# A change to a kernel

A Trainium2 kernel in raw Bass. Each change is traced through the code before it is run; then its result is given, and at the end why.

## The inputs

From the reference program:

~~~python
kernel_name = 'mk_adj_resnorm_d4_adj_256_d163e9'
~~~

The reference program's inputs, by name, type and shape:

~~~text
x: float32 [128, 64, 256]
adj: float32 [64, 64]
L0_gnn_W1: float32 [256, 128]
L0_gnn_b1: float32 [128]
L0_gnn_W2: float32 [128, 256]
L0_gnn_b2: float32 [256]
L1_gnn_Wg0: float32 [256, 256]
L1_gnn_bg0: float32 [256]
L1_gnn_Wg1: float32 [256, 256]
L1_gnn_bg1: float32 [256]
L1_gnn_Wih: float32 [4, 1024, 256]
L1_gnn_Whh: float32 [4, 1024, 256]
L1_gnn_bih: float32 [4, 1024]
L1_gnn_bhh: float32 [4, 1024]
L2_gnn_W1: float32 [512, 256]
L2_gnn_b1: float32 [512]
L2_gnn_g1: float32 [512]
L2_gnn_be1: float32 [512]
L2_gnn_W2: float32 [256, 512]
L2_gnn_b2: float32 [256]
L2_gnn_g2: float32 [256]
L2_gnn_be2: float32 [256]
L3_gnn_Wq: float32 [256, 128]
L3_gnn_bq: float32 [128]
L3_gnn_Wk: float32 [256, 128]
L3_gnn_bk: float32 [128]
L3_gnn_Wv: float32 [256, 128]
L3_gnn_bv: float32 [128]
L3_gnn_Wo: float32 [128, 256]
L3_gnn_bo: float32 [256]
L3_gnn_alpha: float32 []
L3_gnn_gamma: float32 []
~~~

## The kernel

This version passes the check below. Parts that the changes do not touch are left out, as marked.

~~~python
from collections import namedtuple
from contextlib import ExitStack
import concourse.bass as bass
import numpy as np
from concourse import mybir
F32, F32R = mybir.dt.float32, mybir.dt.float32r
ALU = mybir.AluOpType
ACT = mybir.ActivationFunctionType
AX_X = mybir.AxisListType.X
NODES = 64
LEAF = 16
LEAVES = NODES // LEAF
FIRST_SWEEPS = 2 * LEAF
MORE_SWEEPS = (LEAF, 27 * LEAF)
FIRST_NEWTON = 9
MORE_NEWTON = 20
EPS = 2.0 ** -24
TINY = 1e-33
BATCH, WIDTH = 128, 256
TOKENS = BATCH * NODES
TILE = 128
TILES = 4
GROUP = TILE * TILES
GROUPS = TOKENS // GROUP
KD = WIDTH // 128
HID0 = 128
HID2 = 512
FC2 = HID2 // 128
HEAD = 128
SKIPS = 4
NORM_EPS = 1e-5
MASKED = -1e9
def tables():
    r = np.arange(128)
    m, n = np.meshgrid(np.arange(NODES), np.arange(NODES), indexing="ij")
    k16 = np.arange(LEAF)
    cuts = [[LEAF - 1, 3 * LEAF - 1], [2 * LEAF - 1]]
    def merge_rows(level, off):
        width = 2 * LEAF << level
        return np.array([[row == cuts[level][lane // width] + off for lane in range(NODES)] for row in range(NODES)])
    every = {
        "ident": r[:, None] == r[None, :],
        "ident2": r[:, None] % NODES == np.arange(NODES)[None, :],
        "ones": np.ones((128, 128)),
        "step": np.tile(np.arange(128) > 63, (128, 1)),
        "spike": np.tile(np.arange(128) == 63, (128, 1)),
# ... lines 47 to 52 stand in the diff
        "cut": np.isin(np.arange(NODES), [LEAF - 1, 2 * LEAF - 1, 3 * LEAF - 1])[:, None],
        "cutnext": np.isin(np.arange(NODES), [LEAF, 2 * LEAF, 3 * LEAF])[:, None],
        "half": m // (2 * LEAF) == n // (2 * LEAF),
        "fold": np.arange(NODES)[:, None] % (2 * LEAF) == np.arange(2 * LEAF)[None, :],
        "pair": np.arange(NODES)[:, None] // LEAF % 2 == np.arange(2 * LEAF)[None, :] // LEAF,
        "last0": merge_rows(0, 0), "first0": merge_rows(0, 1),
        "last1": merge_rows(1, 0), "first1": merge_rows(1, 1),
    }
    at, parts, where = 0, [], {}
    for name, a in every.items():
        full = np.zeros((128, a.shape[1]), np.float32)
        full[:a.shape[0]] = a
        where[name] = (at, a.shape[0], a.shape[1])
        at += a.shape[1]
        parts.append(full)
    return np.concatenate(parts, 1), where
class Stage(ExitStack):
    def __init__(self, nc):
        super().__init__()
        self.nc, self.semaphores = nc, []
    def semaphore(self, name):
        self.semaphores.append(self.enter_context(self.nc.semaphore(name)))
        return self.semaphores[-1]
    def __exit__(self, *raised):
        if self.semaphores and not raised[0]:
            numbers = sorted(sem.num for sem in self.semaphores)
            starts = [n for n in numbers if n - 1 not in numbers]
            ends = [n + 1 for n in numbers if n + 1 not in numbers]
            with self.nc.Block() as block:
                @block.gpsimd
                def _(pool):
                    for start, end in zip(starts, ends):
                        pool.sem_clear(range(start, end))
        return super().__exit__(*raised)
def magnitude(dve, out, x):
    return dve.scalar_tensor_tensor(out, x, -1.0, x, ALU.mult, ALU.max)
class Count:
    def __init__(self):
        self.n = 0
    def one(self):
        self.n += 1
        return 1
def tridiagonalise(nc, ctx, t, sym, qT, ps, diag, sub, sup, load):
    N, STEPS, SPAN = NODES, NODES - 2, 8
    def sb(name, shape):
        return ctx.enter_context(nc.sbuf_tensor("td_" + name, shape, F32))
    def sem(name):
        return ctx.semaphore("td_" + name)
    rows = [sb(f"row{i}", [N, N]) for i in range(2)]
    mixed, own_n, minus_S = (sb(name, [N, N]) for name in ("mixed", "own_n", "minus_S"))
    turned = [sb(f"turned{i}", [N, N]) for i in range(2)]
    junk = [sb(f"junk{i}", [N, N]) for i in range(4)]
    names = ("norm2", "r_col", "half_sign", "signed2", "norm", "inv", "signed", "prod", "m", "inv_m", "inv_head", "tail2",
             "no_tail", "b", "beta", "b_beta", "uy", "factor", "u_col", "b_u", "b_p", "pu", "b_pu", "x")
    wide = {name: sb("c_" + name, [N, STEPS]) for name in names}
    ident, ones = t["ident"][0:N, 0:N], t["ones"][0:N, 0:1]
# ... lines 109 to 124 stand in the diff
        @block.vector
        def _(dve):
            tt, ts, stt, ttr = dve.tensor_tensor, dve.tensor_scalar, dve.scalar_tensor_tensor, dve.tensor_tensor_reduce
            done = Count()
            chain = [chains[-1]]
            count = {}
            def mark(*made):
                count[made] = done.n + 1
                return done.one()
            def after(*made):
                dve.wait_ge(chain[0], max(count[m] for m in made))
            def minus_update(i):
                e = i + 1
                dve.wait_ge(b_u_ready, i + 1)
                stt(minus_S[:, e:], p[i % 2][:, e:], col("b_u", i), sym[:, e:], ALU.mult,
                    ALU.subtract).then_inc(chain[0], mark("minus_S", i))
# ... lines 141 to 164 stand in the diff
                stt(col("x", i), col("b_u", i), col("b_pu", i), col("b_p", i), ALU.mult,
                    ALU.subtract).then_inc(chain[0], mark("x", i))
            def signed(i):
                dve.wait_ge(norm_ready, i + 1)
# ... lines 169 to 174 stand in the diff
                after(("signed2", i))
                tt(col("prod", i), col("signed2", i), col("inv", i), ALU.mult).then_inc(chain[0], mark("prod", i))
            def update(i):
                after(("x", i), ("minus_S", i))
                stt(sym[:, i + 1:], rows[i % 2][:, i + 1:], col("x", i), minus_S[:, i + 1:], ALU.mult,
                    ALU.subtract).then_inc(s_ready, 1)
            def m(i):
                after(("prod", i))
                tt(col("m", i), col("prod", i), col("signed", i), ALU.add).then_inc(m_ready, 1)
            def scalars(i):
                r, e = rows[i % 2], i + 1
                head = r[:, e:e + 1]
                dve.wait_ge(m_ready, i + 1)
                tt(head, col("m", i), head, ALU.add).then_inc(chain[0], mark("head", i))
                dve.wait_ge(no_tail_ready, i + 1)
                dve.reciprocal(col("inv_m", i), col("m", i)).then_inc(chain[0], mark("inv_m", i))
                after(("head", i))
                dve.reciprocal(col("inv_head", i), head).then_inc(chain[0], mark("inv_head", i))
                after(("inv_m", i))
                stt(col("b", i), col("tail2", i), 0.0, col("inv_m", i), ALU.is_gt,
                    ALU.mult).then_inc(chain[0], mark("b", i))
                dve.wait_ge(y_ready, i + 1)
                ttr(junk[2][:, e:], y[i % 2][:, e:], r[:, e:], 1.0, 0.0, ALU.mult, ALU.add,
                    col("uy", i)).then_inc(chain[0], mark("uy", i))
                after(("b", i), ("inv_head", i))
                tt(col("beta", i), col("b", i), col("inv_head", i), ALU.mult).then_inc(beta_ready, 1)
            def mix(i):
                e = i + 1
                dve.wait_ge(beta_ready, i + 1)
                tt(col("b_beta", i), col("b", i), col("beta", i), ALU.mult).then_inc(chain[0], mark("b_beta", i))
                if e < STEPS:
                    dve.wait_ge(own_n_ready, i + 1)
                    stt(mixed[:, e + 1:], y[i % 2][:, e + 1:], col("b", i), own_n[:, e + 1:], ALU.mult,
                        ALU.subtract).then_inc(chain[0], mark("mixed", i))
# ... lines 209 to 215 stand in the diff
                if i:
                    row(i)
                    b_pu(i - 1)
                    minus_update(i - 1)
# ... lines 220 to 226 stand in the diff
                m(i)
                scalars(i)
                mix(i)
                if i % SPAN == 0:
                    dve.wait_ge(chain[0], done.n)
                    chain[0], done.n = chains[i // SPAN], 0
                    count = dict.fromkeys(count, 0)
                pu(i)
            last = STEPS - 1
            after(("factor", last))
            b_pu(last)
            minus_update(last)
            x(last)
            update(last)
            dve.wait_ge(s_ready, STEPS + 1)
            ttr(junk[0][:, :], sym[:, :], ident, 1.0, 0.0, ALU.mult, ALU.add, diag).then_inc(chain[0], done.one())
            ttr(junk[1][:, :], sym[:, :], t["sup"][:, :], 1.0, 0.0, ALU.mult, ALU.add, sup).then_inc(begun, 1)
            dve.wait_ge(first_ready, 2)
            dve.tensor_copy(sub, own[0][:, 0:1]).then_inc(chain[0], done.one())
            dve.wait_ge(chain[0], done.n)
        @block.scalar
        def _(act):
            act.activation(warm[:, :], ones, ACT.Sqrt).then_inc(warm_ready, 1)
            act.wait_ge(warm_ready, 1)
            def turn(i):
                act.wait_ge(tq_ready, i + 1)
                act.wait_ge(b_u_ready, i + 1)
                if i >= 2:
                    act.wait_ge(q_ready, i - 1)
                act.activation(turned[i % 2][:, :], tq[i % 2], ACT.Copy, scale=col("b_u", i)).then_inc(turned_ready, 1)
            for i in range(STEPS):
# ... lines 258 to 267 stand in the diff
                act.wait_ge(m_ready, i + 1)
                act.activation(col("u_col", i), ident[:, e:e + 1], ACT.Identity, bias=col("r_col", i),
                               scale=col("m", i)).then_inc(u_ready, 1)
                if e < STEPS:
                    act.wait_ge(no_tail_ready, i + 1)
                    act.wait_ge(own_ready, i + 1)
                    act.activation(own_n[:, e + 1:], own[i % 2][:, e + 1:], ACT.Copy,
                                   scale=col("no_tail", i)).then_inc(own_n_ready, 1)
                act.wait_ge(u_ready, i + 1)
                act.wait_ge(beta_ready, i + 1)
# ... lines 278 to 284 stand in the diff
            def turn(i):
                if i:
                    pe.wait_ge(q_ready, i)
                else:
                    pe.wait_ge(begun, 1)
                pe.matmul(tq[i % 2], col("u_col", i).to_broadcast([N, N]), qT[:, :], start=True,
# ... lines 291 to 296 stand in the diff
                          stop=True).then_inc(y_ready, 1)
                if i + 1 < STEPS:
                    pe.matmul(own[i % 2], ident[:, e:e + 1].to_broadcast([N, N]), sym[:, :], start=True,
                              stop=True).then_inc(own_ready, 1)
                pe.wait_ge(u_ready, i + 1)
                pe.matmul(p[i % 2], col("u_col", i).to_broadcast([N, N]), sym[:, :], start=True,
                          stop=True).then_inc(p_ready, 1)
                pe.matmul(p_col[i % 2], sym[:, :], col("u_col", i), start=True, stop=True).then_inc(p_col_ready, 1)
                turn(i)
            pe.wait_ge(begun, 2)
            pe.matmul(own[0][:, 0:1], t["sup"][:, :], sup, start=True, stop=True).then_inc(first_ready, 1)
        @block.sync
        def _(sp):
            load(sp)
        @block.gpsimd
        def _(pool):
            for i in range(STEPS):
                pool.wait_ge(turned_ready, i + 1)
                pool.tensor_tensor(qT[:, :], qT[:, :], turned[i % 2][:, :], ALU.subtract).then_inc(q_ready, 1)
            pool.wait_ge(q_ready, STEPS)
def split_leaves(nc, ctx, t, ps, diag, sub, sup, leaf):
    def sb(name, shape):
        return ctx.enter_context(nc.sbuf_tensor("lf_" + name, shape, F32))
    N = NODES
    chain, cols_ready, rows_ready = (ctx.semaphore("lf_" + s)
                                     for s in ("chain", "cols_ready", "rows_ready"))
    col = sb("col", [N, 12])
    absub, abssup, most, unscale, tmp, d_cut = (col[:, i:i + 1] for i in range(6))
    absrows = sb("absrows", [N, 3, N])
    rows = ps[0:N, 0, 0:3 * N].rearrange("p (a n) -> p a n", a=3)
    cutrows = ps[0:N, 1, 0:2 * N].rearrange("p (a n) -> p a n", a=2)
    masked = sb("masked", [N, 2, N])
    natural = sb("natural", [N, 2, LEAF])
    ends = sb("ends", [N, 4])
    blend = sb("blend", [N, 3, LEAF])
    with nc.Block() as block:
        @block.vector
        def _(dve):
            done = Count()
            magnitude(dve, absub, sub).then_inc(chain, done.one())
            magnitude(dve, abssup, sup).then_inc(chain, done.one())
            dve.wait_ge(chain, done.n)
            magnitude(dve, tmp, diag).then_inc(chain, done.one())
            dve.wait_ge(chain, done.n)
            dve.tensor_tensor(d_cut, tmp, abssup, ALU.max).then_inc(chain, done.one())
            dve.wait_ge(chain, done.n)
            dve.tensor_copy(leaf["start"], d_cut).then_inc(cols_ready, 1)
            dve.wait_ge(rows_ready, 1)
            dve.tensor_reduce(most, rows[:, 0, :], AX_X, ALU.max).then_inc(chain, done.one())
            dve.wait_ge(chain, done.n)
            dve.tensor_copy(leaf["norm"], most).then_inc(chain, done.one())
            dve.reciprocal(unscale, most).then_inc(chain, done.one())
            dve.wait_ge(chain, done.n)
            for c in (diag, sub, sup, absub, abssup):
                dve.tensor_scalar(c, c, unscale, None, ALU.mult).then_inc(chain, done.one())
            dve.wait_ge(chain, done.n)
            dve.tensor_scalar(tmp, abssup, t["cut"][:, :], diag, ALU.mult, ALU.subtract).then_inc(chain, done.one())
            dve.wait_ge(chain, done.n)
            dve.tensor_scalar(d_cut, absub, t["cutnext"][:, :], tmp, ALU.mult, ALU.add).then_inc(chain, done.one())
            dve.tensor_scalar(leaf["sign"], sub, 0.0, 2.0, ALU.is_ge, ALU.mult).then_inc(chain, done.one())
            dve.tensor_scalar(leaf["twice"], abssup, 2.0, None, ALU.mult).then_inc(chain, done.one())
            dve.wait_ge(chain, done.n)
            dve.tensor_scalar(leaf["sign"], leaf["sign"], -1.0, None, ALU.add).then_inc(chain, done.one())
# ... lines 360 to 374 left out
            dve.tensor_scalar(leaf["turn"], leaf["qr"], 2.0, -1.0, ALU.mult, ALU.add).then_inc(chain, done.one())
# ... lines 376 to 402 left out
        def _(pe):
            ident = t["ident"][0:N, 0:N]
            pe.wait_ge(cols_ready, 1)
            pe.matmul(rows[:, 0, :], leaf["start"].to_broadcast([N, N]), ident, start=True,
                      stop=True).then_inc(rows_ready, 1)
            pe.wait_ge(cols_ready, 2)
            pe.matmul(cutrows[:, 0, :], leaf["start"].to_broadcast([N, N]), ident, start=True, stop=True)
            pe.matmul(cutrows[:, 1, :], sup.to_broadcast([N, N]), ident, start=True, stop=True).then_inc(rows_ready, 1)
def sweep_leaves(nc, ctx, t, ps, leaf, x, big, w1, landed):
    N, L, n1, SPAN, BASE = NODES, LEAF, LEAF - 1, 4, 2
    def sb(name, *shape):
        return ctx.enter_context(nc.sbuf_tensor("sw_" + name, [N, *shape], F32))
    def sem(name):
        return ctx.semaphore("sw_" + name)
    d, z = leaf["d"], leaf["z"]
    names = ("ee", "es", "H2", "s4", "R", "dd", "thr", "ns", "pre", "hs", "hsR", "nv", "node", "eb", "dm1", "dm", "dnn", "ad1",
             "dxx", "ndx", "pp", "N2", "rY", "ppn", "ppx", "GX", "G", "x1", "tst", "nm", "eem", "eY", "up", "down",
             "q", "xx", "junk", "zp", "q1", "zero", "flip")
# ... lines 421 to 434 left out
    one = sb("one", 2)
# ... lines 436 to 442 left out
    begun, loop_chain, *after_round = (sem(s) for s in ("begun", "loop", *(f"round{i}" for i in range(len(MORE_SWEEPS)))))
# ... lines 444 to 455 left out
    with nc.Block() as block:
        @block.vector
        def _(dve):
            tt, ts, stt, scan = dve.tensor_tensor, dve.tensor_scalar, dve.scalar_tensor_tensor, dve.tensor_tensor_scan
            done = Count()
            chain = [begun]
            count = {}
            def mark(made):
                count[made] = done.n + 1
                return done.one()
# ... lines 466 to 470 left out
            def after(*made):
                reach(chain[0], max(count[m] for m in made))
# ... lines 473 to 478 left out
            def begin():
# ... lines 480 to 491 left out
                ts(E["junk"], leaf["e"][:, 0:n1], leaf["unit"], None, ALU.mult).then_inc(c, done.one())
                ts(E["xx"], leaf["e"][:, 0:n1], 0.0, 2.0, ALU.is_ge, ALU.mult).then_inc(c, done.one())
                dve.wait_ge(c, done.n)
                tt(E["ee"], E["junk"], E["junk"], ALU.mult).then_inc(c, mark("ee"))
                ts(E["es"], E["xx"], -1.0, None, ALU.add).then_inc(c, mark("es"))
                stt(E["dd"], d[:, 0:n1], EPS * EPS, d[:, 1:L], ALU.mult, ALU.mult).then_inc(c, done.one())
                tt(SH[1][:, 2, :], d[:, 0:n1], d[:, 1:L], ALU.subtract).then_inc(c, mark("H"))
# ... lines 499 to 501 left out
            def sweep(turn, before, following, last=None):
# ... lines 503 to 515 left out
                ts(E["hs"], SH[turn % 2][:, 2, :], 0.0, 0.5, ALU.is_ge, ALU.subtract).then_inc(chain[0], mark("hs"))
# ... lines 517 to 539 left out
                dve.tensor_tensor_reduce(E["junk"], st[:, 1:L], E["nv"], 1.0, 0.0, ALU.mult, ALU.add,
# ... lines 541 to 572 left out
                stt(V["ndx"], st[:, 0:L], nsig, V["dxx"], ALU.mult, ALU.subtract).then_inc(chain[0], mark("ndx"))
# ... lines 574 to 595 left out
                ts(sg[:, :], Pp[:, :], 0.0, 0.5, ALU.is_ge, ALU.subtract).then_inc(sg_ready, 1)
# ... lines 597 to 626 left out
                tt(d, V["G"], V["x1"], ALU.subtract).then_inc(chain[0], mark("d"))
# ... lines 628 to 637 left out
                tt(SH[following % 2][:, 2, :], d[:, 0:n1], d[:, 1:L], ALU.subtract).then_inc(chain[0], mark("H"))
# ... lines 639 to 660 left out
            def flips():
                next_chain(after_round[-1])
                dve.wait_ge(pool_done, 1)
                ts(E["junk"], SA[:, 2, :], leaf["turn"], 0.0, ALU.mult, ALU.is_ge).then_inc(chain[0], mark("right"))
# ... lines 665 to 667 left out
                stt(E["nv"], SA[:, 1, :], 0.0, E["junk"], ALU.is_ge, ALU.is_equal).then_inc(chain[0], mark("same"))
# ... lines 669 to 679 left out
            dve.wait_ge(begun, done.n)
# ... lines 681 to 705 left out
        def _(act):
# ... lines 707 to 709 left out
            def sweep(turn, before):
# ... lines 711 to 715 left out
                act.activation(V["dm"], V["dm1"], ACT.Identity, bias=1.0, scale=1.0).then_inc(dm_ready, 1)
                act.wait_ge(neb_ready, turn)
                act.activation(E["eb"], C1[:, 1, 1, BASE + 2:BASE + 1 + L], ACT.Copy, scale=-1.0).then_inc(eb_ready, 1)
# ... lines 719 to 722 left out
            def move_turned(g):
# ... lines 724 to 726 left out
                act.activation(xT[:, :, :], XT, ACT.Copy).then_inc(xt_moved, 1)
            def move_product(g):
                act.wait_ge(xw_ready, g + 1)
                act.activation(big[:, 0, g * GROUP:(g + 1) * GROUP], XW, ACT.Copy).then_inc(xw_moved, 1)
# ... lines 731 to 748 left out
        def _(pool):
# ... lines 750 to 755 left out
            def sweep(turn, before):
# ... lines 757 to 790 left out
                if before:
                    reach(q1_ready, before)
                    tt(z, V["q1"], CZ[:, 1, 1:L + 1], ALU.subtract).then_inc(z_ready, 1)
# ... lines 794 to 796 left out
            def turn_z(turn):
# ... lines 798 to 808 left out
                tt(z, V["q1"], CZ[:, 1, 1:L + 1], ALU.subtract).then_inc(z_ready, 1)
# ... lines 810 to 836 left out
        def _(pe):
            landed(pe)
            for g in range(GROUPS):
                if g:
                    pe.wait_ge(xt_moved, g)
                for k in range(KD):
                    for i in range(TILES):
                        mm = pe.transpose(XT[:, k, i * TILE:(i + 1) * TILE],
                                          x[:, g * TILES + i, k * 128:(k + 1) * 128], t["ident"][:, :])
# ... lines 846 to 857 left out
class Merge:
    def __init__(self, nc, ctx, t, ps, leaf, level):
# ... lines 860 to 862 left out
        self.own = t["fold"] if level == 0 else t["ident"][0:NODES, 0:NODES]
        wide = [NODES, self.width]
        (self.d, self.rel0, self.dd, self.right, self.z, self.zz2, self.inact, self.act, self.nearest, self.zz,
         self.guarded, self.rel, self.t1, self.p, self.zp, self.junk, self.za, self.zs, self.vec) = (
# ... lines 867 to 871 left out
        one = sb("one", [NODES, len(names) + FIRST_NEWTON])
# ... lines 873 to 877 left out
        (self.chain, self.loop, self.d_ready, self.z_ready, self.nact_ready, self.moving_ready, self.total_ready,
         self.vec_ready, self.n2_ready, self.vt_ready, self.vt_moved, self.root_ready, self.prod_ready) = (
            ctx.semaphore(f"mg{level}_" + s) for s in (
# ... lines 881 to 885 left out
        self.done = Count()
def join_leaves(nc, ctx, t, ps, leaf, lam, qT, m, splits, landed):
    N = NODES
# ... lines 889 to 893 left out
    def sem(name):
        return ctx.semaphore("jl_" + name)
# ... lines 896 to 902 left out
    junk = sb("junk", [N, N])
# ... lines 904 to 913 left out
    with nc.Block() as block:
        @block.vector
        def _(dve):
            tt, ts, stt, ttr = (dve.tensor_tensor, dve.tensor_scalar, dve.scalar_tensor_tensor,
# ... lines 918 to 924 left out
            def poles(g, lam):
# ... lines 926 to 929 left out
                ts(g.rel0[:, :], g.D, lam, None, ALU.subtract).then_inc(chain, done.one())
# ... lines 931 to 941 left out
            def interval(g, lam, rho, rho2):
# ... lines 943 to 950 left out
                ttr(g.junk[:, :], g.zz2[:, :], g.own[:, :], 1.0, 0.0, ALU.mult, ALU.add,
# ... lines 952 to 1002 left out
                ttr(g.zp[:, :], g.p[:, :], g.zz[:, :], 1.0, 0.0, ALU.mult, ALU.add, s["a"]).then_inc(chain, done.one())
                dve.wait_ge(chain, done.n)
                ttr(g.junk[:, :], g.zp[:, :], g.p[:, :], 1.0, 0.0, ALU.mult, ALU.add, s["b"]).then_inc(chain, done.one())
# ... lines 1006 to 1017 left out
                ts(g.rel[:, :], g.guarded[:, :], s["shift"], s["actc"], ALU.subtract, ALU.mult).then_inc(chain, done.one())
# ... lines 1019 to 1023 left out
                ts(g.keep[:, :], t["ident"][0:N, 0:N], s["nact"], None, ALU.mult).then_inc(g.nact_ready, 1)
                tt(s["org"], s["shift"], lam, ALU.add).then_inc(chain, done.one())
                dve.wait_ge(chain, done.n)
            def newton(g, u, u_next, chain, done):
# ... lines 1028 to 1032 left out
                ttr(g.zp[:, :], g.p[:, :], g.zz[:, :], 1.0, 0.0, ALU.mult, ALU.add, s["a"]).then_inc(chain, done.one())
                dve.wait_ge(chain, done.n)
                ttr(g.junk[:, :], g.zp[:, :], g.p[:, :], 1.0, 0.0, ALU.mult, ALU.add, s["b"]).then_inc(chain, done.one())
# ... lines 1036 to 1061 left out
            def vectors(g, u):
# ... lines 1063 to 1069 left out
                ttr(g.junk[:, :], g.vec[:, :], g.vec[:, :], 1.0, 0.0, ALU.mult, ALU.add,
# ... lines 1071 to 1092 left out
            ttr(junk[:, 0:LEAF], leaf["d"], t["unit"][:, :], 1.0, 0.0, ALU.mult, ALU.add,
# ... lines 1094 to 1113 left out
            ttr(junk[:, :], M0.PROD, coupleT[:, :], 1.0, 0.0, ALU.mult, ALU.add,
# ... lines 1115 to 1130 left out
            for rows in halves:
                dve.tensor_copy(m["spread"][rows, rows], U[rows, :]).then_inc(u_moved, 1)
# ... lines 1133 to 1135 left out
        def _(act):
            def root(g):
                act.wait_ge(g.vt_ready, 1)
                act.activation(g.vT[:, :], g.VT, ACT.Copy).then_inc(g.vt_moved, 1)
                act.wait_ge(g.n2_ready, 1)
                act.activation(g.s["nn"], g.s["n2b"], ACT.Sqrt).then_inc(g.root_ready, 1)
            for half in range(2):
                act.activation(twin[:, half, :], t["ident"][0:N, 0:N], ACT.Copy).then_inc(twin_ready, 1)
            act.wait_ge(zct_ready, 1)
            act.activation(zcT[:, :], ZCT, ACT.Copy).then_inc(zct_moved, 1)
            act.activation(minus[:, :], t["ident"][:, :], ACT.Copy, scale=-1.0).then_inc(minus_ready, 1)
            landed(act)
            for raw, high, _ in splits:
                act.activation(high.bitcast(F32R), raw, ACT.Copy).then_inc(high_ready, 1)
            for i, (_, _, low) in enumerate(splits):
                act.wait_ge(rest_ready, i + 1)
                act.activation(low.bitcast(F32R), REST, ACT.Copy).then_inc(rest_moved, 1)
            root(M0)
            act.wait_ge(wt_ready, 1)
            act.activation(wT[:, :], WT, ACT.Copy).then_inc(wt_moved, 1)
            root(M1)
            act.wait_ge(ut_ready, 1)
            for rows in halves:
                act.activation(m["spreadT"][rows, rows], UT[rows, :], ACT.Copy).then_inc(ut_moved, 1)
            act.wait_ge(ut_moved, 3)
        @block.tensor
        def _(pe):
            ident = t["ident"][0:N, 0:N]
# ... lines 1164 to 1166 left out
            def turn_vectors(g):
                pe.wait_ge(g.nact_ready, 1)
                pe.matmul(g.VT, g.own[:, :], g.keep[:, :], start=True, stop=False)
                pe.wait_ge(g.vec_ready, 1)
                pe.matmul(g.VT, g.vec[:, :], ident, start=False, stop=True).then_inc(g.vt_ready, 1)
# ... lines 1172 to 1179 left out
            pe.matmul(M0.D, lam_half[:, :], M0.own[:, :], start=True, stop=True).then_inc(M0.d_ready, 1)
            pe.transpose(ZCT, flat, ident).then_inc(zct_ready, 1)
            pe.wait_ge(couple_ready, 2)
            pe.transpose(CT, couple[:, 1, :], ident).then_inc(ct_ready, 1)
            pe.wait_ge(minus_ready, 1)
            for i, (raw, high, _) in enumerate(splits):
# ... lines 1186 to 1188 left out
                pe.matmul(REST, t["ident"][:, :], raw, start=True, stop=False)
# ... lines 1190 to 1196 left out
            pe.matmul(M1.D, lam1[:, :].to_broadcast([N, N]), ident, start=True, stop=True).then_inc(M1.d_ready, 1)
            pe.wait_ge(zrow_ready, 1)
            pe.matmul(M1.Z, zrow[:, :].to_broadcast([N, N]), ident, start=True, stop=True).then_inc(M1.z_ready, 1)
            pe.wait_ge(znt_ready, 1)
            pe.wait_ge(rest_moved, len(splits))
            pe.transpose(Z1, znT[:, :], ident).then_inc(z1_ready, 1)
# ... lines 1203 to 1210 left out
            pe.transpose(U, ut[:, :, :].rearrange("p a n -> p (a n)"), ident).then_inc(u_ready, 1)
# ... lines 1212 to 1215 left out
    N = NODES
# ... lines 1217 to 1229 left out
def block_diagonal(dve, chain, done, out, src):
    for half in range(2):
        rows = slice(NODES * half, NODES * (half + 1))
        dve.tensor_copy(out[rows, NODES * half:NODES * (half + 1)], src[rows, :]).then_inc(chain, done.one())
def prepare(nc, ctx, t, ps, m, adj, adjT, bg0, alpha, gamma, sym, landed):
    N = NODES
# ... lines 1236 to 1238 left out
    rows = sb("rows", [128, 4, N])
    names = ("outdeg", "indeg", "own", "deg", "live", "safe", "dinv", "deg2", "dinv2", "parent", "mix", "half")
    c = {name: cols[:, i:i + 1] for i, name in enumerate(names)}
    chain, deg_ready, dinv_ready, cols_ready, rows_ready, half_ready = (
        ctx.semaphore("pr_" + s) for s in (
# ... lines 1244 to 1246 left out
    with nc.Block() as block:
# ... lines 1248 to 1258 left out
        def _(pe):
            pe.wait_ge(cols_ready, 1)
            for i, name in enumerate(("dinv", "dinv2", "mix", "outdeg")):
                mm = pe.matmul(rowps[:, i, :], c[name][0:N, :].to_broadcast([N, 128]), t["ident"][0:N, 0:N],
# ... lines 1263 to 1265 left out
        def _(dve):
# ... lines 1267 to 1270 left out
            dve.tensor_tensor_reduce(work[:, :], adj[:, :], ident2[:, :], 1.0, 0.0, ALU.mult, ALU.add,
                                     c["own"]).then_inc(chain, done.one())
            dve.wait_ge(chain, done.n)
            ts(c["deg"], c["outdeg"], c["indeg"], c["own"], ALU.add, ALU.subtract).then_inc(chain, done.one())
# ... lines 1275 to 1285 left out
            dve.tensor_copy(rows[:, :, :], rowps).then_inc(chain, done.one())
            stt(lap[:, :], ident2[:, :], c["deg"], adj[:, :], ALU.mult, ALU.subtract).then_inc(chain, done.one())
            stt(lapT[:, :], ident2[:, :], c["deg"], adjT[:, :], ALU.mult, ALU.subtract).then_inc(chain, done.one())
# ... lines 1289 to 1292 left out
            stt(lap[:, :], lap[:, :], c["dinv"], rows[:, 0, :], ALU.mult, ALU.mult).then_inc(chain, done.one())
            stt(lapT[:, :], lapT[:, :], c["dinv"], rows[:, 0, :], ALU.mult, ALU.mult).then_inc(chain, done.one())
            stt(work[:, :], work[:, :], c["dinv2"], rows[:, 1, :], ALU.mult, ALU.mult).then_inc(chain, done.one())
# ... lines 1296 to 1301 left out
            tt(work[:, :], adjT[:, :], ident2[:, :], ALU.subtract).then_inc(chain, done.one())
            dve.wait_ge(chain, done.n)
            tt(work[:, :], work[:, :], rows[:, 2, :], ALU.mult).then_inc(chain, done.one())
# ... lines 1305 to 1314 left out
class CountedNorm:
    def __init__(self, nc, ctx, name, sums=None, memory=None, shared=None):
# ... lines 1317 to 1323 left out
        self.added, self.measured, self.var_ready, self.rstd_ready, self.half_ready, self.powered, self.written = (
            ctx.semaphore(name + s) for s in (
# ... lines 1326 to 1345 left out
        done = 2 * TILES * g
# ... lines 1347 to 1361 left out
    def normalise(self, act, g, out, tiles=range(TILES)):
        act.wait_ge(self.rstd_ready, g + 1)
        for i in tiles:
            act.activation(out[:, i, :], self.r(g)[:, i, :], ACT.Identity, bias=self.shift[:, i, :],
                           scale=self.rstd[:, i, :]).then_inc(self.written, 1)
# ... lines 1367 to 1375 left out
def spectral_and_mixing(nc, ctx, memory, ps, m, w, x, residual, big, first, biases, first_nodes):
    def sb(name, shape):
        return memory.enter_context(nc.sbuf_tensor("s_" + name, shape, F32))
    def sem(name):
        return ctx.semaphore("s_" + name)
# ... lines 1381 to 1396 left out
    STEPS = GROUPS + 4
# ... lines 1398 to 1403 left out
    def tensor(pe):
# ... lines 1405 to 1470 left out
        for s in range(STEPS - 1):
# ... lines 1472 to 1488 left out
    def scalar(act):
# ... lines 1490 to 1492 left out
        def move_mixed(g):
# ... lines 1494 to 1496 left out
            act.activation(mixed[:, :], MIXED, ACT.Copy).then_inc(uh_moved, 1)
        def move_a1(g):
# ... lines 1499 to 1501 left out
            act.activation(agg1[:, HIGH].bitcast(F32R), A1, ACT.Copy).then_inc(a1_moved, 1)
# ... lines 1503 to 1505 left out
        def move_b(g):
# ... lines 1507 to 1509 left out
            act.activation(agg2[:, HIGH].bitcast(F32R), B, ACT.Copy).then_inc(b_moved, 1)
# ... lines 1511 to 1513 left out
        for s in range(STEPS):
# ... lines 1515 to 1526 left out
    def vector(dve):
# ... lines 1528 to 1558 left out
        def low(g, moved, agg, psum, given):
            dve.wait_ge(moved, g + 1)
            dve.tensor_tensor(agg[:, LOW].bitcast(F32R), psum, agg[:, HIGH], ALU.subtract).then_inc(given, 1)
        for s in range(STEPS):
# ... lines 1563 to 1578 left out
    def gpsimd(pool):
# ... lines 1580 to 1584 left out
        def split_weights(g):
# ... lines 1586 to 1590 left out
            else:
                pool.wait_ge(split, half + 1)
                pool.tensor_tensor(low[:, at].bitcast(F32R), raw[:, at], high[:, at], ALU.subtract).then_inc(split, 1)
# ... lines 1594 to 1596 left out
        for g in range(GROUPS):
# ... lines 1598 to 1607 left out
            if g == 14:
                first_nodes.subtract(pool)
# ... lines 1610 to 1652 left out
class BatchNorm:
    def __init__(self, nc, ctx, semaphores, name, stats, chunks, bias, gain, shift, scale, offset):
# ... lines 1655 to 1657 left out
        self.scale, self.offset, self.per = scale, offset, chunks // 2
# ... lines 1659 to 1661 left out
        self.aggregated, self.chain, self.var_ready, self.power_ready = (
            [semaphores.semaphore(f"{name}{s}{i}") for i in range(2)] for s in (
# ... lines 1664 to 1677 left out
    def finish(self, eng, i, own_power=False):
# ... lines 1679 to 1684 left out
        eng.tensor_tensor(diff, self.bias[:, at], mean, ALU.subtract).then_inc(self.chain[i], 1)
# ... lines 1686 to 1688 left out
        eng.tensor_tensor(self.scale[:, at], var[:, :, 0], self.gain[:, at], ALU.mult).then_inc(self.chain[i], 1)
        eng.wait_ge(self.chain[i], 3)
        eng.tensor_tensor(diff, diff, self.scale[:, at], ALU.mult).then_inc(self.chain[i], 1)
# ... lines 1692 to 1695 left out
class FirstNodes:
    def __init__(self, big, nodes_in, chain, ready):
        self.cut, self.nodes_in, self.chain, self.ready = Windows(big, 1), nodes_in, chain, ready
# ... lines 1699 to 1703 left out
    def subtract(self, pool):
        pool.wait_ge(self.chain, KD)
        for k in range(KD):
            pool.tensor_tensor(self.part(k, 1).bitcast(F32R), self.cut.nodes(k, 0, 0), self.part(k, 0),
                               ALU.subtract).then_inc(self.chain, 1)
        pool.wait_ge(self.chain, 2 * KD)
        pool.sem_inc(self.ready, 1)
def lstm_and_widen(nc, ctx, memory, t, ps, m, big, x, sources, biases, kept, odd, nodes_in, even, w, wide,
# ... lines 1712 to 1716 left out
    I, FG, G, O = range(4)
# ... lines 1718 to 1726 left out
    raw_landed, raw_ready, raw_used, last_pass, wide_landed, wide_ready, odd_free = (
        ctx.semaphore("l_" + s) for s in ("raw_landed", "raw_ready", "raw_used", "last_pass", "wide_landed",
                                          "wide_ready", "odd_free"))
    gates_ready, banks_free, high_ready, low_ready, gates_moved, c_ready, t_ready, gates_used = (
        [ctx.semaphore(f"l_{s}{j}") for j in range(KD)] for s in (
            "gates_ready", "banks_free", "high_ready", "low_ready", "gates_moved", "c_ready", "t_ready", "gates_used"))
    nodes_used = [ctx.semaphore(f"l_nodes_used{i}") for i in range(2)]
    dve_chain, pool_chain, weights_ready = (
        ctx.semaphore("l_" + s) for s in ("dve_chain", "pool_chain", "weights_ready"))
    input_ready = [ctx.semaphore(f"l_input_ready{j}") for j in range(KD)]
    turned, a_ready, highed, lowed, f_ready, f_moved, f_seen, layer1_ready = (
        ctx.semaphore("j_" + s) for s in ("turned", "a_ready", "highed", "lowed", "f_ready", "f_moved", "f_seen",
# ... lines 1739 to 1749 left out
    def low_of(eng, p, at, src):
        high, low = (weights[p][part][:, bass.ds(at, src.shape[1])] for part in PARTS)
        return eng.tensor_tensor(low.bitcast(F32R), src, high, ALU.subtract)
    def high_nodes(eng, cut, k, u, step, slot):
        return eng.tensor_copy(cut.windows(nodes_in[:, slot, HIGH, k, :]).bitcast(F32R), cut.nodes(k, u, step))
    def low_nodes(eng, cut, k, u, step, slot):
        return eng.tensor_tensor(cut.windows(nodes_in[:, slot, LOW, k, :]).bitcast(F32R), cut.nodes(k, u, step),
                                 cut.windows(nodes_in[:, slot, HIGH, k, :]), ALU.subtract)
# ... lines 1758 to 1761 left out
    with nc.Block() as block:
# ... lines 1763 to 1803 left out
        def _(pe):
# ... lines 1805 to 1808 left out
            def turn(g):
                if g == EARLY:
                    pe.wait_ge(banks_free[0], 1)
                elif g > EARLY:
                    pe.wait_ge(ln.added, g)
                if g == GROUPS - GROUPS // cuts[SKIPS].rounds:
                    pe.wait_ge(layer1_ready, KD)
                T = turn_banks(g)
                for k in range(KD):
                    for i in range(TILES):
                        at = g * GROUP + i * TILE
                        mm = pe.transpose(T[:, i, k * 128:(k + 1) * 128], big[:, k, at:at + TILE], t["ident"][:, :])
                mm.then_inc(turned, 1)
# ... lines 1822 to 1923 left out
        def _(act):
            spectral.scalar(act)
            spectral.stored(act)
            def high(g):
                act.wait_ge(a_ready, g + 1)
                act.activation(agg[:, g % 2, HIGH].bitcast(F32R), A, ACT.Copy).then_inc(highed, 1)
            def keep(g, c):
# ... lines 1931 to 1933 left out
                act.activation(kept_chunk(big, x, g, c), F[:, c, :], ACT.Copy).then_inc(f_moved, 1)
# ... lines 1935 to 2001 left out
        def _(dve):
# ... lines 2003 to 2010 left out
            def low(g):
                dve.wait_ge(highed, g + 1)
                dve.tensor_tensor(agg[:, g % 2, LOW].bitcast(F32R), A, agg[:, g % 2, HIGH],
                                  ALU.subtract).then_inc(lowed, 1)
# ... lines 2015 to 2024 left out
            for cut in cuts.values():
# ... lines 2026 to 2043 left out
                def new_state(u, step, j):
# ... lines 2045 to 2055 left out
                    return dve.tensor_tensor(low.bitcast(F32R), h_full[:, j, 0:n], high, ALU.subtract)
# ... lines 2057 to 2096 left out
        def _(pool):
# ... lines 2098 to 2128 left out
            for cut in cuts.values():
# ... lines 2130 to 2133 left out
                if cut.p == SKIPS:
# ... lines 2135 to 2142 left out
                    for _, at, parts in wide:
                        pool.tensor_tensor(parts[:, LOW, :].bitcast(F32R), raw[:, at:at + MATRIX // 2],
                                           parts[:, HIGH, :], ALU.subtract).then_inc(pool_chain, done.one())
# ... lines 2146 to 2157 left out
def normalised_products(nc, ctx, ps, w, x, normed, big, stats, first_bn, bn, h, load):
    def sem(name):
        return ctx.semaphore("n_" + name)
# ... lines 2161 to 2192 left out
    def relu(act, g, chunks=range(FC2)):
        for c in chunks:
# ... lines 2195 to 2197 left out
            act.activation(f, f, ACT.Relu, bias=first_bn.offset[:, c:c + 1],
                           scale=first_bn.scale[:, c:c + 1]).then_inc(relu_ready, 1)
    def ahead(act):
        relu(act, 0, range(first_bn.per))
    def scalar(act):
        relu(act, 0, range(first_bn.per, FC2))
        relu(act, 1)
        for g in range(GROUPS):
# ... lines 2206 to 2208 left out
            if g < LAST:
                act.activation(group(big, g), O[g % 2], ACT.Copy).then_inc(o_moved, 1)
            else:
                for j in range(KD):
                    act.wait_ge(o_seen, KD * g + j + 1)
                    act.activation(group(big, g)[:, j, :], O[g % 2][:, j, :], ACT.Copy).then_inc(o_moved, 1)
# ... lines 2215 to 2224 left out
    def vector(dve):
        def low(g):
            for c in range(FC2):
                dve.wait_ge(highed, FC2 * g + c + 1)
                dve.tensor_tensor(h[:, g % 2, LOW, c, :].bitcast(F32R), kept_chunk(big, x, g, c),
                                  h[:, g % 2, HIGH, c, :], ALU.subtract).then_inc(lowed, 1)
# ... lines 2231 to 2275 left out
def attention(nc, ctx, memory, tensors, t, ps, m, w, x, big, kept, bn, out, landed, moved, back):
    def sem(name):
        return ctx.semaphore("a_" + name)
# ... lines 2279 to 2296 left out
    S = ps[:, 7, 0:TILES * NODES].rearrange("p (a n) -> p a n", a=TILES)
# ... lines 2298 to 2303 left out
    STEPS = GROUPS + 3
# ... lines 2305 to 2309 left out
    def tensor(pe):
        def turn(g):
            if g >= 2:
                pe.wait_ge(v_moved, 2 * (g - 1))
            for k in range(KD):
                pe.wait_ge(h_moved, KD * g + k + 1)
                for i in range(TILES):
                    mm = pe.transpose(T[:, i, k * 128:(k + 1) * 128], h[:, k, i * TILE:(i + 1) * TILE],
                                      t["ident"][:, :])
            mm.then_inc(t_ready, 1)
        def join_weights():
            landed(pe)
            moved(pe)
            for k in range(KD):
                mm = pe.transpose(WVT[:, k * 128:(k + 1) * 128], w["wv"][:, k, :], t["ident"][:, :])
# ... lines 2325 to 2389 left out
        def turn_x3(g):
            if g:
                pe.wait_ge(qk_moved, 2 * g)
            for i in range(TILES):
                pe.wait_ge(ln1.written, TILES * g + i + 1)
                for k in range(KD):
                    mm = pe.transpose(XT[:, k, i * TILE:(i + 1) * TILE], x[:, g * TILES + i, k * 128:(k + 1) * 128],
                                      t["ident"][:, :])
            mm.then_inc(xt_ready, 1)
        join_weights()
        for s in range(STEPS):
# ... lines 2401 to 2416 left out
    def scalar(act):
        def fetch(g):
            if g:
                act.wait_ge(t_ready, g)
            for k in range(KD):
                if g == 0:
                    bn.given(act, k)
                act.activation(h[:, k, :], group(big, g)[:, k, :], ACT.Identity, bias=bn.offset[:, k:k + 1],
                               scale=bn.scale[:, k:k + 1]).then_inc(h_moved, 1)
                if g == 0 and k == 0:
                    join_weights()
        def join_weights():
            act.wait_ge(weights_ready, 2)
            act.activation(wvo[:, HIGH].rearrange("p k n -> p (k n)").bitcast(F32R), WVO,
                           ACT.Copy).then_inc(weights_moved, 1)
        def high_xT(g):
# ... lines 2433 to 2435 left out
            act.activation(xT[:, HIGH].bitcast(F32R), XT, ACT.Copy).then_inc(xt_high, 1)
# ... lines 2437 to 2445 left out
        def move_e(g):
# ... lines 2447 to 2449 left out
            act.activation(eT[:, :, :], ET, ACT.Copy).then_inc(et_moved, 1)
# ... lines 2451 to 2458 left out
        act.activation(wvT[:, :, :].rearrange("p k n -> p (k n)"), WVT, ACT.Copy).then_inc(weights_moved, 1)
        fetch(0)
        for s in range(STEPS):
# ... lines 2462 to 2477 left out
    def vector(dve):
# ... lines 2479 to 2484 left out
        def join_weights():
            dve.wait_ge(weights_moved, 2)
            dve.tensor_tensor(wvo[:, LOW].rearrange("p k n -> p (k n)").bitcast(F32R), WVO,
                              wvo[:, HIGH].rearrange("p k n -> p (k n)"), ALU.subtract).then_inc(weights_summed, 1)
            dve.tensor_tensor(bvo[:, :], BVO, w["bo"][:, :], ALU.add).then_inc(weights_summed, 1)
            dve.wait_ge(weights_summed, 3)
        def low_xT(g):
            dve.wait_ge(xt_high, g + 1)
            dve.tensor_tensor(xT[:, LOW].bitcast(F32R), XT, xT[:, HIGH], ALU.subtract).then_inc(xt_low, 1)
        def softmax(g):
# ... lines 2495 to 2504 left out
            dve.tensor_tensor(s3[:, :, :], s2[:, :, :], top[:, :, :].to_broadcast(wide),
                              ALU.subtract).then_inc(soft, 1)
# ... lines 2507 to 2537 left out
        dve.tensor_tensor(fin1T[:, :], m["finT"][:, :], t["ident"][:, :], ALU.add).then_inc(weights_summed, 1)
        join_weights()
        for s in range(STEPS):
# ... lines 2541 to 2555 left out
    def gpsimd(pool):
# ... lines 2557 to 2563 left out
        for i, (parts, source) in enumerate(pairs):
            pool.wait_ge(prepared, i + 2)
            pool.tensor_tensor(parts[:, LOW].bitcast(F32R), source[:, :, :], parts[:, HIGH],
                               ALU.subtract).then_inc(prepared, 1)
        bn.finish(pool, 0, own_power=True)
        bn.power(pool, 1)
        for s in range(STEPS):
# ... lines 2571 to 2584 left out
def kernel_body(nc, x_in, adj_in, adjT_in, tab_in, W, out, where):
    with Stage(nc) as ctx:
# ... lines 2587 to 2591 left out
        ps = ctx.enter_context(nc.psum_tensor("ps", [128, 8, 512], F32))
        tab = sb("tab", [128, tab_in.shape[1]])
        t = {name: tab[0:rows, at:at + width] for name, (at, rows, width) in where.items()}
# ... lines 2595 to 2616 left out
        begun = ctx.semaphore("begun")
        def by_rows(name):
            return W[name].rearrange("(k p) n -> p k n", p=128)
        with ExitStack() as second:
# ... lines 2621 to 2650 left out
            with Stage(nc) as first:
# ... lines 2652 to 2657 left out
                with nc.Block() as block:
                    @block.sync
                    def _(sp):
                        for rows in halves:
                            sp.dma_start(adj[rows, :], adj_in).then_inc(loaded, 16)
# ... lines 2663 to 2666 left out
                    def _(act):
                        for rows in halves:
                            act.dma_start(adjT[rows, :], adjT_in).then_inc(loaded, 16)
# ... lines 2670 to 2673 left out
                    def _(dve):
                        names = ("spread", "spreadT", "mixT", "hatT", "finT")
                        for name in names:
                            dve.memset(m[name][:, :], 0.0).then_inc(begun, 1)
                        dve.wait_ge(begun, len(names))
# ... lines 2679 to 2724 left out
    both = np.stack([np.asarray(inputs[name]) for name in _LSTM]).reshape(2, SKIPS, 4 * WIDTH, KD, 128)
# ... lines 2726 to 2742 left out
~~~

## The check

Each version is built for the chip and then run in the instruction-level simulator with its race detector on. The run must end, and the outputs must be finite and agree with the reference within bounds. A version can fail by a data race, a semaphore race, a deadlock, NaN or inf, wrong values, a read of memory that it has not written, or a refusal by the build. The simulator fills memory that was never written with NaN and refuses most reads of bytes that still belong to an earlier tile. The race detector takes semaphore waits and drains, with what follows from them, as order. Queue order serves between TensorE's matmuls and transposes, except in the row-tile case below; on another engine it does not order a compute instruction's write after an earlier compute instruction's read, whatever the distance. It also counts as data races, when nothing orders them, two engines on one PSUM bank and 32-partition quadrant, reads included; two matmuls from different row tiles of one tiling mode into one bank and quadrant; and two Pool instructions in which different Q7 cores both read or both write the same 16 partitions, the cores being counted from each operand's start partition. A wait on an engine's compute instruction covers its earlier compute instructions. Most reads of SBUF or PSUM bytes last written under another tensor's name are refused, padding included.

## Change 1, to the kernel above

~~~diff
--- before.py
+++ after.py
@@ -47,6 +47,7 @@
         "below": m > n + 1,
         "sub": m == n + 1,
         "sup": n == m + 1,
+        "upto": n <= m,
         "leaf": m // LEAF == n // LEAF,
         "unit": k16[None, :] == np.arange(NODES)[:, None] % LEAF,
         "flip": k16[None, :] == LEAF - 1 - np.arange(NODES)[:, None] % LEAF,
@@ -109,16 +110,18 @@
     warm = sb("warm", [N, 1])
     y, own, p = ([ps[0:N, 2 * a + i, 0:N] for i in range(2)] for a in range(3))
     p_col = [ps[0:N, 6, i:i + 1] for i in range(2)]
+    turned_row = [ps[0:N, 6, 2 + i:3 + i] for i in range(2)]
     tq = [ps[0:N, 7, i * N:(i + 1) * N] for i in range(2)]
     chains = [sem(f"chain{i}") for i in range(-(-STEPS // SPAN) + 1)]
     (norm2_ready, r_col_ready, norm_ready, tail2_ready, no_tail_ready, m_ready, b_u_ready, u_ready,
      y_ready, own_ready, p_ready, p_col_ready, s_ready, tq_ready, turned_ready, q_ready, first_ready, warm_ready,
-     begun, beta_ready, own_n_ready, b_p_ready) = (
+     begun, beta_ready, own_n_ready, b_p_ready, row_ready, turned_row_ready) = (
         sem(s) for s in (
             "norm2_ready", "r_col_ready", "norm_ready", "tail2_ready", "no_tail_ready", "m_ready",
             "b_u_ready", "u_ready", "y_ready", "own_ready", "p_ready", "p_col_ready", "s_ready", "tq_ready",
             "turned_ready", "q_ready", "first_ready", "warm_ready", "begun", "beta_ready", "own_n_ready",
-            "b_p_ready"))
+            "b_p_ready", "row_ready",
+            "turned_row_ready"))
     def col(name, i):
         return wide[name][:, i:i + 1]
     with nc.Block() as block:
@@ -141,24 +144,20 @@
             def row(i):
                 after(("factor", i - 1), ("mixed", i - 1))
                 stt(rows[i % 2][:, i + 1:], rows[(i - 1) % 2][:, i + 1:], col("factor", i - 1), mixed[:, i + 1:], ALU.mult,
-                    ALU.subtract).then_inc(chain[0], mark("row", i))
+                    ALU.subtract).then_inc(row_ready, 1)
             def pu(i):
                 dve.wait_ge(p_ready, i + 1)
                 stt(col("pu", i), p[i % 2][:, i + 1:i + 2], col("m", i), col("uy", i), ALU.mult,
                     ALU.add).then_inc(chain[0], mark("pu", i))
             def norm2(i):
                 r, e = rows[i % 2], i + 1
-                after(("row", i))
+                dve.wait_ge(row_ready, i + 1)
                 ttr(junk[0][:, e:], r[:, e:], r[:, e:], 1.0, TINY, ALU.mult, ALU.add,
                     col("norm2", i)).then_inc(norm2_ready, 1)
                 ts(col("half_sign", i), r[:, e:e + 1], 0.0, -0.5, ALU.is_ge, ALU.add).then_inc(chain[0], mark("half_sign", i))
             def b_pu(i):
                 after(("pu", i))
                 tt(col("b_pu", i), col("pu", i), col("beta", i), ALU.mult).then_inc(chain[0], mark("b_pu", i))
-            def r_col(i):
-                r, e = rows[i % 2], i + 1
-                ttr(junk[1][:, e:], r[:, e:], ident[:, e:], 1.0, 0.0, ALU.mult, ALU.add,
-                    col("r_col", i)).then_inc(r_col_ready, 1)
             def x(i):
                 after(("b_pu", i))
                 dve.wait_ge(b_p_ready, i + 1)
@@ -169,6 +168,7 @@
                 dve.reciprocal(col("inv", i), col("norm", i)).then_inc(chain[0], mark("inv", i))
                 if i == 0:
                     after(("half_sign", i))
+                dve.wait_ge(turned_row_ready, i + 1)
                 tt(col("signed2", i), col("norm2", i), col("half_sign", i),
                    ALU.mult).then_inc(chain[0], mark("signed2", i))
                 tt(col("signed", i), col("norm", i), col("half_sign", i), ALU.mult).then_inc(chain[0], mark("signed", i))
@@ -209,7 +209,9 @@
                 after(("b_beta", i))
                 tt(col("factor", i), col("uy", i), col("b_beta", i), ALU.mult).then_inc(chain[0], mark("factor", i))
             dve.wait_ge(first_ready, 1)
-            dve.tensor_copy(rows[0][:, 1:], own[1][:, 1:]).then_inc(chain[0], mark("row", 0))
+            dve.memset(rows[0][:, 0:1], 0.0).then_inc(chain[0], done.one())
+            dve.memset(rows[1][:, 0:2], 0.0).then_inc(chain[0], done.one())
+            dve.tensor_copy(rows[0][:, 1:], own[1][:, 1:]).then_inc(row_ready, 1)
             dve.tensor_copy(qT[:, :], ident).then_inc(begun, 1)
             dve.sem_inc(s_ready, 1)
             for i in range(STEPS):
@@ -220,7 +222,6 @@
                 norm2(i)
                 if i:
                     x(i - 1)
-                r_col(i)
                 if i:
                     update(i - 1)
                 signed(i)
@@ -258,10 +259,11 @@
                 r, e = rows[i % 2], i + 1
                 act.wait_ge(norm2_ready, i + 1)
                 act.activation(col("norm", i), col("norm2", i), ACT.Sqrt).then_inc(norm_ready, 1)
+                act.wait_ge(turned_row_ready, i + 1)
+                act.activation(col("r_col", i), turned_row[i % 2], ACT.Copy,
+                               scale=t["upto"][0:N, e:e + 1]).then_inc(r_col_ready, 1)
                 act.activation(junk[3][:, e + 1:], r[:, e + 1:], ACT.Square,
                                accum_out=col("tail2", i)).then_inc(tail2_ready, 1)
-                if i >= 1:
-                    turn(i - 1)
                 act.wait_ge(tail2_ready, i + 1)
                 act.activation(col("no_tail", i), col("tail2", i), ACT.Relu, bias=1.0,
                                scale=-3e38).then_inc(no_tail_ready, 1)
@@ -278,7 +280,7 @@
                 act.activation(col("b_u", i), col("u_col", i), ACT.Copy, scale=col("beta", i)).then_inc(b_u_ready, 1)
                 act.wait_ge(p_col_ready, i + 1)
                 act.activation(col("b_p", i), p_col[i % 2], ACT.Copy, scale=col("beta", i)).then_inc(b_p_ready, 1)
-            turn(STEPS - 1)
+                turn(i)
         @block.tensor
         def _(pe):
             pe.matmul(own[1], ident[:, 0:1].to_broadcast([N, N]), sym[:, :], start=True, stop=True).then_inc(first_ready, 1)
@@ -291,6 +293,9 @@
                           stop=True).then_inc(tq_ready, 1)
             for i in range(STEPS):
                 e = i + 1
+                pe.wait_ge(row_ready, i + 1)
+                pe.matmul(turned_row[i % 2], rows[i % 2][:, :], ident[:, 0:1], start=True,
+                          stop=True).then_inc(turned_row_ready, 1)
                 pe.wait_ge(r_col_ready, i + 1)
                 pe.wait_ge(s_ready, i + 1)
                 pe.matmul(y[i % 2], col("r_col", i).to_broadcast([N, N]), sym[:, :], start=True,
~~~

### Trace

1. The hunks in order.
- `tables`: new table `"upto": n <= m`, 64×64.
- Declarations: `turned_row` is PSUM bank 6, columns 2 and 3, partitions 0–63, beside `p_col` in columns 0 and 1. New semaphores `row_ready`, `turned_row_ready`.
- `row(i)` increments `row_ready` instead of the chain.
- `norm2(i)` waits on `row_ready >= i+1`. The VectorE `r_col(i)` is deleted.
- `signed(i)` gains a wait on `turned_row_ready >= i+1`.
- Prologue: memsets of `rows[0][:, 0:1]` and `rows[1][:, 0:2]` on the chain. The copy into `rows[0][:, 1:]` increments `row_ready`.
- The call `r_col(i)` leaves the loop.
- ScalarE: `r_col` is copied from `turned_row[i % 2]` with scale `t["upto"][0:N, e:e + 1]`. `turn(i - 1)` leaves mid-loop.
- ScalarE: `turn(i)` ends each trip.
- TensorE: a matmul of all of `rows[i % 2]` with `ident[:, 0:1]` into `turned_row[i % 2]`.

2. Values. The old `r_col[p]` was the sum over n ≥ e of `r[p, n]·ident[p, n]`, so `r[p, p]` for p ≥ e and 0 below. The matmul gives `out[m] = rows[0, m]`. The rows are the same on every partition: `own[1]` comes from `ident[:, 0:1].to_broadcast([N, N])` against `sym`, and `y`, `own` also use broadcast operands. `upto[p, e]` is `e <= p`, so the mask matches the old range. The largest e is 62, inside 64 columns. The values agree provided the masked columns are finite.

3. Are all bytes of `rows[i % 2][:, :]` written before the matmul reads them? At i=0, the memset covers column 0 and the copy covers 1–63. At i=1, `row(1)` writes `rows[1][:, 2:]` and the memset covers 0–1. At i=2, `row(2)` writes `rows[0][:, 3:]`, and columns 1–2 keep trip 0's finite values. At i=61, `row(61)` writes columns 62–63 over finite data. The memsets precede the copy on VectorE, and a wait on an engine's compute instruction covers its earlier compute instructions, so `pe.wait_ge(row_ready, 1)` orders them.

4. Counts. `row_ready` gets 1 from the copy and 1 from each of `row(1)` to `row(61)`, 62 in all, and the last wait is for 62. `turned_row_ready` and `r_col_ready` each have one incrementer, 62 times. The memsets raise `done.n` by 2, and the marks use `done.n + 1`, so chain targets follow. No wait can be met by two sources.

5. Does a VectorE write to `rows[i % 2]` race the new matmul read? `scalars(i)` writes `head = r[:, e:e + 1]` through `tt(head, col("m", i), head, ALU.add)`. Earlier in the trip, `signed(i)` has `dve.wait_ge(turned_row_ready, i + 1)`, which closes it. `row(i + 2)` comes after that wait too. ScalarE's `Square` reads `r[:, e + 1:]` after `norm2_ready`, which follows `row_ready`.

6. Bank 6, TensorE against ScalarE. The Trainium skill, page "PSUM — Partial Sum Buffer", states that two engines on one bank and quadrant collide even at disjoint columns. There are two writers and two readers per trip.
- The `r_col(i)` read follows its write through `turned_row_ready`.
- The `p_col(i)` write follows `pe.wait_ge(r_col_ready, i + 1)`.
- The `b_p(i)` read follows `p_col_ready`.
- The `r_col(i+1)` read and `b_p(i)` are on the same engine.
One pair is left: the `b_p(i)` read against the `turned_row(i+1)` write.

7. What orders that pair? Take i=0. TensorE issues the `p_col[0]` matmul, then `turn(0)` after `begun >= 1` into bank 7, then `pe.wait_ge(row_ready, 2)`, then the write of `turned_row[1]`. ScalarE reads `p_col[0]` after `p_col_ready >= 1` and increments `b_p_ready`.
- `row(1)` waits only on `("factor", 0)` and `("mixed", 0)`. These follow `beta_ready >= 1`, `own_n_ready >= 1` and `y_ready >= 1`.
- The `own_n` activation stands before `b_u` and `b_p` on ScalarE, so that wait does not cover `b_p(0)`.
- `pu(0)` waits on `p_ready`, which is TensorE's semaphore.
- The only printed wait on `b_p_ready` is in `x(i)`, and `x(0)` comes after `row(1)` and `norm2(1)`.
So `row_ready = 2` carries no order from `b_p(0)`.

8. The other direction: does ScalarE's `b_p(0)` wait for the `turned_row[1]` write? Its wait on `turned_row_ready >= 2` comes in trip 1, after the read. Neither access is ordered before the other. Both touch bank 6 on partitions 0–63, quadrants 0 and 1, from two engines, which the check counts as a data race. In the passing version the next write into bank 6 was `p_col(1)`, behind `pe.wait_ge(u_ready, 2)`, an activation later than `b_p(0)` on ScalarE. The new matmul has no such cover.

9. Later trips. At i=1, TensorE's `turn(1)` waits `q_ready >= 1`, which follows `turned_ready >= 1`, ScalarE's `turn(0)`. That covers `b_p(0)` only, not `b_p(1)`, so `turned_row(2)` meets `b_p(1)` unordered. At i=30, `q_ready >= 30` covers `b_p(29)` only. The last open pair is `b_p(60)` against `turned_row(61)`.

10. Bank 7 after the move of `turn`. ScalarE's `turn(i)` reads `tq[i % 2]` after `tq_ready >= i+1`. TensorE's `turn(i+1)` writes the bank after `q_ready >= i+1`, which Pool raises only after `turned_ready >= i+1`. That orders them. `turned[i % 2]` is rewritten after `q_ready >= i-1`, which covers Pool's read in trip i−2.

11. Is there a cycle of waits? ScalarE's `turn(i)` needs `tq_ready >= i+1`. TensorE's `turn(i)` needs `u_ready >= i+1` and `q_ready >= i`, both from earlier ScalarE work. `r_col(i)` needs `turned_row(i)`, which needs `row(i)`, which rests on trip i−1 only. `y(i)` needs `s_ready >= i+1` from `update(i-1)`, which stands before `signed(i)` and of other engines needs only work of trip i−1, such as `b_p(i-1)` and `b_u(i-1)`. Every wait can be met.

12. Removed waits and operands. The deleted `r_col(i)` held no wait of its own. Its increment used to tell ScalarE and TensorE that `norm2(i)` and `x(i-1)` had finished. ScalarE still has `norm2_ready`, and TensorE gets `x(i-1)` through `s_ready`. `junk[0]` is rewritten by `norm2(i+1)` after the wait on `norm_ready`, which follows `norm2(i)`. A Copy activation from PSUM with a pointer scale and an fp32 SBUF output uses only accesses ScalarE has. The matmul writes one fp32 column inside one bank. `start=True` clears bits, not data, and no group accumulates in bank 6. The table grows by 256 bytes per partition, and the allocation lines are left out.

13. Weighing. Values, first writes, counts and liveness close on printed lines. The one fault is the unordered pair on bank 6: ScalarE's read of `p_col[i % 2]` against TensorE's write of `turned_row[(i+1) % 2]`. No wait or drain links them on any schedule, and the pair first arises between trips 0 and 1. The forecast is a data race by PSUM bank conflict.

Verdict before the run: it fails with a data race (chance of passing: 7 in 100).

### Result

The version failed with a data race.

~~~text
PsumBankConflict: PSUM bank conflict (core 0): PE WRITE(ps) and the earlier Activation READ(ps) both use PSUM bank 6, partitions 0-31, and nothing orders them: the earlier instruction is Activation instruction #14 and engine PE is only synchronized with Activation instructions through #12.
Prior Instruction I-2876 : ACT Activation wait:S[td_p_col_ready]>=1 out=[dt.float32@td_c_b_p_set:[[62, 64], [1, 1]]] in=[dt.float32@ps_set+3072:[[4096, 64], [1, 1]], 0, dt.float32@td_c_beta_set:[[62, 64], [1, 1]], 0] func=ActivationFunctionType.Copy  update:S[td_b_p_ready]++1
Current Instruction I-4172 :  PE Matmult wait:S[td_row_ready]>=2 out=[dt.float32@ps_set+3075:[[4096, 64], [1, 1]]] in=[dt.float32@tab_set:[[1314, 64], [1, 1]], dt.float32@td_row1_set:[[64, 64], [1, 64]]] start_tensor_calc=True stop_tensor_calc=True tile_size=(64, 64) tile_position=(0, 0)  update:S[td_turned_row_ready]++1
~~~

## Trying a fix

Steps 6 to 9 found this: Activation #14 is `b_p(0)`, reading `p_col[0]` in bank 6, and the `PE` write, waiting `td_row_ready` >= 2, is `turned_row[1]`; cover stops at #12. TensorE must wait for `b_p_ready >= i` before that matmul, from trip 1 on.

~~~diff
--- before.py
+++ after.py
@@ -294,4 +294,6 @@
             for i in range(STEPS):
                 e = i + 1
+                if i:
+                    pe.wait_ge(b_p_ready, i)
                 pe.wait_ge(row_ready, i + 1)
                 pe.matmul(turned_row[i % 2], rows[i % 2][:, :], ident[:, 0:1], start=True,
~~~

Only ScalarE raises `b_p_ready`, once per trip, so `>= i` covers `b_p(i - 1)` and closes the pair in every trip. That read needs `p_col(i - 1)`, already issued by TensorE, so no cycle arises. The next increment follows `p_col(i)`, which stands after the new wait. `r_col(i)` is covered by the `tail2_ready` wait before `u_col` reads it. The risk left is a later fault that the first one hid, in moved code or numerical values. Chance of passing: 88 in 100.

The patched version passed the check.

The pass confirms that the added wait orders the pair in every trip and that no second fault was hidden. The patched version was not run on a chip. The patch cures the fault and gives up the overlap of `turned_row(i)` with `b_p(i - 1)`. "TensorE must wait" is too strong: `row(i)` on VectorE could hold the same wait before raising `row_ready`. `b_p(i - 1)` also needs `beta_ready`, which rests on the earlier `y(i - 1)`.

## Why change 1 failed

The rule that decides the case comes from the Trainium skill's page "PSUM — Partial Sum Buffer": two engines on one bank and quadrant collide even at disjoint columns. Before the change, the next write to bank 6 was `p_col(i)`, behind `pe.wait_ge(u_ready, i + 1)`, which covers `b_p(i - 1)`.

A chip would be harmed when the two accesses overlap (not run). The page reports status 1004 and mostly wrong data for a colliding whole-bank reader, less for smaller footprints.

The trace in hindsight. Steps 7 and 8 decided it, and their finding holds.

Step 12 is false in "used to tell ScalarE and TensorE". Only TensorE waits on `r_col_ready`, and ScalarE's `u_col` was ordered after the old `r_col(i)` through `m_ready`. The trace skipped the new same-engine read of `r_col` by `u_col`, which `act.wait_ge(tail2_ready, i + 1)` closes.

The patched version's pass bears out, in the simulator, the steps on values, first writes, counts and liveness. The failing run reported the first pair alone, so the later pairs of step 9 were not shown one by one. Step 12 left the space sum unformed, and the build accepted the table.

To carry over. When a new matmul output is placed in spare columns of a PSUM bank already in use, list every ScalarE and VectorE access to that bank and quadrant. Check that waits at or before the matmul on TensorE, directly or through other engines, put it after each earlier one, including the previous trip's last read, and that each later one waits for the matmul.
